# A change to a kernel

A Trainium2 kernel in raw Bass. Each change is traced through the code before it is run; then its result is given, and at the end why.

## The inputs

From the reference program:

~~~python
kernel_name = 'mk_vit_tower_d1_tok_img512_r4_83a207'
~~~

The reference program's inputs, by name, type and shape:

~~~text
x: float32 [64, 3, 112, 112]
L0_tok_W_patch: float32 [768, 128]
L0_tok_b_patch: float32 [128]
L0_tok_pos_embed: float32 [1, 49, 128]
L0_tok_W_coord: float32 [128, 8]
L0_tok_b_coord: float32 [8]
L0_tok_W_spinor: float32 [128, 4]
L0_tok_b_spinor: float32 [4]
L0_tok_W_embed: float32 [8, 128]
L0_tok_b_embed: float32 [128]
L0_tok_ln_gamma: float32 [128]
L0_tok_ln_beta: float32 [128]
L0_tok_W_out: float32 [128, 128]
L0_tok_b_out: float32 [128]
L0_attn_Lambda_re: float32 [128, 64]
L0_attn_Lambda_im: float32 [128, 64]
L0_attn_P: float32 [128, 64, 2]
L0_attn_B: float32 [128, 64, 2]
L0_attn_C: float32 [128, 64, 2]
L0_attn_D: float32 [128]
L0_attn_log_step: float32 [128]
L0_ffn_gate_w: float32 [8, 128]
L0_ffn_gate_b: float32 [8]
L0_ffn_sw1: float32 [2, 512, 128]
L0_ffn_sb1: float32 [2, 512]
L0_ffn_sw2: float32 [2, 128, 512]
L0_ffn_sb2: float32 [2, 128]
L0_ffn_rw1: float32 [8, 512, 128]
L0_ffn_rb1: float32 [8, 512]
L0_ffn_rw2: float32 [8, 128, 512]
L0_ffn_rb2: float32 [8, 128]
~~~

## The kernel

This version passes the check below. Parts that the changes do not touch are left out, as marked.

~~~python
from contextlib import ExitStack
import concourse.bass as bass
from concourse import mybir
F32 = mybir.dt.float32
F32R = mybir.dt.float32r
F16 = mybir.dt.float16
BF16 = mybir.dt.bfloat16
I32 = mybir.dt.int32
U32 = mybir.dt.uint32
ALU = mybir.AluOpType
ACT = mybir.ActivationFunctionType
AX = mybir.AxisListType
B, C, IMG, P = 64, 3, 112, 16
NH = IMG // P
L = NH * NH
D = 128
DC, DS = 8, 4
N = 64
F = 512
FO = F // 128
NS, E = 2, 8
NX = NS + E
T = B * L
PAIR = 2 * L
NPAIR = B // 2
GP = 4
GT = GP * PAIR
NG = T // GT
TILES = 4
TI = B // TILES
TR = TI * NH
HR = TR // 2
KT = C * 2
HP = D // 2
CH = HP // TILES
CONV_H = 16
CONVS = D // CONV_H
HB = 4
HALF = HB // 2
W_OUT = 3
W_CONV = 12
W_END = 17
LN_EPS = 1e-5
KIND = 8
BLK = 256
NB = (2 * T + E * (BLK - 1)) // BLK
SLOTS = NB * BLK
TILES_OF = BLK // 128
NQ = SLOTS // 128
NSH = NG * NS
RW = FO + F + FO * D + D
NJ = NPAIR * 2
JG = 16
NCNT = (T + BLK - 1) // BLK
AHEAD = 4
WB = 3
RKS = 4
LEAD = 6
EVERY = 3
ORDER = list(range(LEAD))
# ... lines 61 to 64 left out
AT = {n: q for q, n in enumerate(ORDER)}
NU = len(ORDER)
S_EXP = 2
S_TURN = 3
# ... lines 69 to 71 left out
NV = V_B1 + NX * FO
def tower(nc, x, W_patch, b_patch, pos_embed, W_coord, b_coord, W_spinor, b_spinor, W_embed, b_embed,
# ... lines 74 to 76 left out
    with ctx:
        base = (nc.sbuf_base + 31) // 32 * 32
        end = {}
        def place(name, shape, region, dt=F32):
            size = 2 if dt in (F16, BF16) else 4
            for n in shape[1:]:
                size *= n
            at = end[region]
            end[region] = (at + size + 31) // 32 * 32
            return nc.alloc_sbuf_tensor_at(name, shape, dt, offset=at)
        def region(name, start, size):
            end[name] = start
            return start + size
        def sem(name):
            return ctx.enter_context(nc.semaphore(name))
        at = base
        SA, SB_, SC, SH = 2 * NX * F * 8, PAIR * D * 4, 2 * NX * F * 4, NPAIR * D * 4
# ... lines 94 to 97 left out
        at = region("h", at, SH)
# ... lines 99 to 164 left out
        shiftby = place("shiftby", [PAIR, E], "y")
        ownsum = place("ownsum", [1, NB], "y")
        ownint = place("ownint", [1, NB], "y", I32)
        pos = place("pos", [PAIR, 2, NPAIR], "y")
        posi = place("posi", [PAIR, NJ], "y", I32)
# ... lines 170 to 175 left out
        flag = place("flag", [128, NQ], "y")
        take = place("take", [128, NQ], "y", U32)
        srcf = place("srcf", [128, NQ], "y")
        give = place("give", [128, NQ], "y", U32)
        st2 = place("st2", [PAIR, NPAIR, 6], "y")
        mv2 = place("mv2", [PAIR, NPAIR, 2], "y")
        rs2 = place("rs2", [PAIR, NPAIR], "y")
        sf2 = place("sf2", [PAIR, NPAIR], "y")
        assert end["y"] <= end["b"], (end["y"], end["b"])
        xg = [place(f"xg{i}", [128, TILES_OF, D], "x") for i in range(AHEAD)]
        x32 = [place(f"x32{i}", [D, BLK], "x") for i in range(2)]
        og = [place(f"og{i}", [128, TILES_OF, D], "x") for i in range(2)]
        ymx = [place(f"ymx{i}", [PAIR, GP, D], "x") for i in range(4)]
        assert end["x"] <= end["u"] + SH, (end["x"], end["u"])
        Vr = place("Vr", [128, HP, KIND], "b1")
        Vq = place("Vq", [128, HP, KIND], "b1")
        VR = place("VR", [128, CH, 2 * KIND], "b1")
        VQ = place("VQ", [128, CH, 2 * KIND], "b1")
# ... lines 194 to 197 left out
        RT = place("RT", [128, CH, L], "b1")
        QT = place("QT", [128, CH, L], "b1")
# ... lines 200 to 210 left out
        ym = [place(f"ymg{i}", [PAIR, GP, D], "g") for i in range(4)]
        ym = [(ym if c % 2 == 0 else ymx)[c // 2] for c in range(NG)]
        more = place("more", [PAIR, E, NCNT], "g")
        owner = place("owner", [1, NB, E], "g")
        assert end["g"] <= base_h, (end["g"], base_h)
        h = place("h", [PAIR, NPAIR, D], "h")
# ... lines 217 to 243 left out
        k0 = place("k0", [PAIR, 2 * GP], "k")
        none = place("none", [PAIR, 2 * GP], "k")
        ones = place("ones", [1, PAIR], "k", F32R)
        bhi = place("bhi", [1, 2, D], "k", F32R)
        blo = place("blo", [1, 2, D], "k", F32R)
        ksb = place("ksb", [L, D], "k")
        rev = place("rev", [PAIR, E], "k")
        assert end["k"] <= nc.sbuf_usable_end, (end["k"], nc.sbuf_usable_end)
        kpad = nc.dram_tensor("kpad", [HB, 2 * L, D // HB], F32).ap()
        yd = nc.dram_tensor("yd", [T, D], F32).ap()
        rd = nc.dram_tensor("rd", [2 * T + SLOTS, D], F32).ap()
        bank = [ctx.enter_context(nc.psum_tensor(f"bank{i}", [128, 512], F32)) for i in range(8)]
        ld_par, ld_tok, ld_vec, ld_wp = sem("ld_par"), sem("ld_tok"), sem("ld_vec"), sem("ld_wp")
        ld_x = [sem(f"ld_x{c}") for c in range(C)]
        ld_raw, ld_skip, ld_zero, ld_zero0 = sem("ld_raw"), sem("ld_skip"), sem("ld_zero"), sem("ld_zero0")
        ld_rbb = sem("ld_rbb")
        ld_toep = [sem(f"ld_toep{i}") for i in range(HB)]
        ld_w = [sem(f"ld_w{i}") for i in range(WB)]
        gathered = [sem(f"gathered{i}") for i in range(AHEAD)]
        scattered = [sem(f"scattered{i}") for i in range(2)]
        ld_r = [sem(f"ld_r{i}") for i in range(RKS)]
        st_zero, st_k, st_out = sem("st_zero"), sem("st_k"), [sem(f"st_out{i}") for i in range(2)]
        st_y = sem("st_y")
        lsrep_ready, par_T, ls_T, vec_T = sem("lsrep_ready"), sem("par_T"), sem("ls_T"), sem("vec_T")
        wcT_ready, wce_T, tok_const, s2_ready = sem("wcT_ready"), sem("wce_T"), sem("tok_const"), sem("s2_ready")
        zero_ready, coef_ready, pool_const = sem("zero_ready"), sem("coef_ready"), sem("pool_const")
        bias_ready = sem("bias_ready")
        b_ready, sq_ready, rec_ready, q_ready = (sem(n) for n in ("b_ready", "sq_ready", "rec_ready", "q_ready"))
        cauchy_done, kf_ready, kf_T, kk_ready, at_ready, k_T, k_ready = (sem(n) for n in (
            "cauchy_done", "kf_ready", "kf_T", "kk_ready", "at_ready", "k_T", "k_ready"))
        tp_done = [sem(f"tp_done{i}") for i in range(2)]
        tp_copied = [sem(f"tp_copied{i}") for i in range(2)]
        x_sorted = [sem(f"x_sorted{c}") for c in range(C)]
        proj_done, xT_ready, a_done, mani_read, xtok_ready, xtok_used, xn_ready = (
            [sem(f"{n}{i}") for i in range(2)] for n in
            ("proj_done", "xT_ready", "a_done", "mani_read", "xtok_ready", "xtok_used", "xn_ready"))
        xnT_done, xnT_ready, wout_done, h_ready, u_ready = (
            [sem(f"{n}{i}") for i in range(2)] for n in
# ... lines 282 to 292 left out
        acc_ready, sum_T, h_added = sem("acc_ready"), sem("sum_T"), sem("h_added")
        tin_done, x_ready, og_ready = (sem(n) for n in ("tin_done", "x_ready", "og_ready"))
        scl_ready, out_ready = sem("scl_ready"), sem("out_ready")
        block = ctx.enter_context(nc.Block())
        def weights(i):
            if i < NS:
                return ws1[:, i, 0, :]
            if i < NX:
                return tab[:, i - NS, FO:FO + F]
            if i < NX + NS:
                return ws2[:, i - NX, :]
            return tab[:, i - NX - NS, FO + F:FO + F + FO * D]
        def shared_at(q):
            return 0 <= q < NU and ORDER[q] < NSH
        def routed_at(q):
            return 0 <= q < NU and ORDER[q] >= NSH
        def width(q):
            return GT if ORDER[q] < NSH else BLK
        def bias1(n, o):
            if n < NSH:
                at = V_B1 + FO * (n % NS) + o
                return vcol[:, at:at + 1]
            return wb[(n - NSH) % WB][:, o:o + 1]
        def tokens(c):
            return bass.ds(GT * c, GT)
        def rows(v):
            return v.unsqueeze(0)
        def y32(c):
            return yf[:, tokens(c)]
        def over_l(v, k):
            return v[:, bass.ds(CH * k, CH)].unsqueeze(2).broadcast_to([128, CH, L])
        def cauchy_b(engine, ops, k):
            ops.tensor_tensor(bT[:, :, :], over_l(s2, k), tan2[:, :].unsqueeze(1).broadcast_to([128, CH, L]), ALU.mult)
            engine.drain()
            ops.tensor_tensor(bT[:, :, :], bT[:, :, :], over_l(par[:, 7, :], k), ALU.subtract).then_inc(b_ready, 1)
        def conv_weights(i):
            return W_CONV + i * (W_END - W_CONV) // CONVS
        def conv_channel(i):
            return (i * CONV_H + D // 2) % D
        def pairs(k, half):
            return bass.ds(2 * GP * k + GP * half, GP)
        @block.sync
        def _(sp_):
            def load_x(k, c):
                src = x[bass.ds(TI * k, TI), c].rearrange("b (p i) w -> b p (i w)", p=NH)
                sp_.dma_start(Xc[c][:, :], src).then_inc(ld_x[c], 16)
            def load(dst, src, s):
                sp_.dma_start(dst, src).then_inc(s, 16)
# ... lines 341 to 369 left out
            def zero_block(b, lo, hi, s):
                src = kpad[lo:hi, L:2 * L, :].rearrange("b l h -> b (l h)").unsqueeze(0).broadcast_to([L, hi - lo, L * D // HB])
                dst = Tt[b * L:(b + 1) * L, lo:hi, b * L:(b + 1) * L, :].rearrange("m b l h -> m b (l h)")
                sp_.dma_start(dst, src).then_inc(s, 16)
            def toeplitz(block):
                for b in range(2):
                    src = bass.AP(kpad.tensor, block * 2 * L * (D // HB), [[D // HB, L], [1, L * D // HB]])
                    dst = Tt[b * L:(b + 1) * L, block, (1 - b) * L:(2 - b) * L, :].rearrange("m l h -> m (l h)")
                    sp_.dma_start(dst, src).then_inc(ld_toep[block], 16)
# ... lines 379 to 386 left out
            zero_block(0, 0, HALF, ld_zero0)
            for block in range(HALF):
                toeplitz(block)
            for half in range(2):
                sp_.wait_ge(proj_done[half], TILES)
            sp_.dma_start(rbb[:, :, :], rb2.unsqueeze(0).broadcast_to([128, E, D])).then_inc(ld_rbb, 16)
            def store_y(c):
                sp_.wait_ge(y_ready[c % 2], c // 2 + 1)
                dst_ = yd.rearrange("(i p) d -> i p d", p=NPAIR)[:, GP * c:GP * (c + 1), :]
                sp_.dma_start(dst_, ym[c][:, :, :]).then_inc(st_y, 16)
            def load_weights(i):
                e = sp_.value_load(ownint[0:1, i:i + 1], min_val=0, max_val=E - 1)
                if i >= WB:
                    sp_.wait_ge(og_ready, i - WB + 1)
                sp_.dma_start(wb[i % WB][:, :], tab[:, bass.ds(e, 1), :].rearrange("p e f -> p (e f)")).then_inc(ld_w[i % WB], 16)
            def load_routed(c):
                if c == 0:
                    for i in range(2):
                        sp_.wait_ge(scattered[i], 16 * TILES_OF * (NB // 2))
                if c >= RKS:
                    sp_.wait_ge(out_ready, c - RKS + 1)
                part = rd[0:2 * T, :].rearrange("(i p k) d -> i p k d", p=NPAIR, k=2)[:, GP * c:GP * (c + 1), :, :]
                sp_.dma_start(rk[c % RKS][:, :, :, :], part).then_inc(ld_r[c % RKS], 16)
            def store(c):
                sp_.wait_ge(out_ready, c + 1)
                dst_ = out.rearrange("b l d -> (b l) d")[GT * c:GT * (c + 1), :].rearrange("(p i) d -> i p d", p=GP)
                sp_.dma_start(dst_, osb[c % 2][:, :, :]).then_inc(st_out[c % 2], 16)
            for c in range(NG):
                store_y(c)
            sp_.wait_ge(own_ready, 1)
            sp_.wait_ge(w_hi, 2 * NX)
            sp_.wait_ge(biases_in, 1)
            for i in range(NB):
                load_weights(i)
            for c in range(RKS):
                load_routed(c)
            for c in range(NG):
# ... lines 424 to 429 left out
        def _(pool):
            def load(dst, src):
                pool.dma_start(dst, src).then_inc(ld_vec, 16)
            load(prow[:, :], pos_embed[0])
            for at, src in ((V_BPATCH, rows(b_patch)), (V_GAMMA, rows(ln_gamma)), (V_BETA, rows(ln_beta)), (V_RB2, rb2),
                            (V_SB2, sb2), (V_B1, sb1.rearrange("e (o p) -> (e o) p", p=128)),
                            (V_B1 + NS * FO, rb1.rearrange("e (o p) -> (e o) p", p=128))):
                load(vrows[at:at + src.shape[0], :], src)
            load(wcrow[:, :], W_coord)
            load(gwrow[:, :], gate_w)
# ... lines 440 to 449 left out
            nc.gpsimd.memset(mhalf[:, :], -0.5).then_inc(pool_const, 1)
            pool.wait_ge(pool_const, 1)
            def inv_std(i, n):
                nc.gpsimd.tensor_tensor(rstd[i][:, 0:n], mv[i][:, 0:n, 1], eps[:, 0:n], ALU.add)
                pool.drain()
                return nc.gpsimd.tensor_tensor(rstd[i][:, 0:n], rstd[i][:, 0:n], mhalf[:, 0:n], ALU.pow)
            def shifts(i, n):
                pool.drain()
                nc.gpsimd.tensor_tensor(shift[:, 0:n], mv[i][:, 0:n, 0], rstd[i][:, 0:n], ALU.mult)
                pool.drain()
                return nc.gpsimd.tensor_tensor(shift[:, 0:n], none[:, 0:n], shift[:, 0:n], ALU.subtract)
            for k in range(TILES + 1):
                if k < TILES:
                    if k == 0:
                        pool.wait_ge(coef_ready, 1)
                    else:
                        pool.wait_ge(cauchy_done, k)
                    for b in range(2):
                        part, cols, turn = slice(64 * b, 64 * b + 64), slice(KIND * b, KIND * (b + 1)), slice(CH * k, CH * (k + 1))
                        nc.gpsimd.tensor_copy(VR[part, :, cols], Vr[part, turn, :])
                        nc.gpsimd.tensor_copy(VQ[part, :, cols], Vq[part, turn, :])
                        pool.drain()
                    pool.wait_ge(rec_ready, k + 1)
                    nc.gpsimd.tensor_tensor(RT[:, :, :], dT[:, :, :], over_l(a1, k), ALU.mult)
                    nc.gpsimd.tensor_tensor(QT[:, :, :], dT[:, :, :], bT[:, :, :], ALU.mult).then_inc(q_ready, 1)
                if k >= 1:
                    pool.wait_ge(stats_ready[1], k)
                    inv_std(1, 2 * GP)
                    shifts(1, 2 * GP).then_inc(rstd_ready[1], 1)
                if k < TILES - 1:
                    pool.drain()
                    cauchy_b(pool, nc.gpsimd, k + 1)
                if k < TILES:
                    pool.wait_ge(stats_ready[0], k + 1)
                    inv_std(0, 2 * GP).then_inc(rstd_ready[0], 1)
            G = nc.gpsimd
            pool.wait_ge(conv_done, 1)
            G.iota(colf[:, :], [[1, 128]], base=0, channel_multiplier=0, allow_small_or_imprecise_dtypes=True)
            G.iota(pidf[:, :], [[0, 1]], base=0, channel_multiplier=1, allow_small_or_imprecise_dtypes=True)
            G.iota(step256[:, :], [[BLK, NCNT]], base=0, channel_multiplier=0, allow_small_or_imprecise_dtypes=True)
            G.iota(idf[:, :], [[1, NPAIR]], base=-(T // 2), channel_multiplier=NPAIR, allow_small_or_imprecise_dtypes=True)
            G.iota(dump[:, :], [[128, NQ]], base=T, channel_multiplier=1, allow_small_or_imprecise_dtypes=True)
            G.iota(rowof[:, :, :], [[1, 128], [0, JG]], base=0, channel_multiplier=0, allow_small_or_imprecise_dtypes=True)
            G.memset(nothing[:, :], 0.0)
            G.memset(keep[:, :, 1:NPAIR + 1], 1.0)
            G.memset(keep[:, :, 0:1], 0.0)
            G.memset(allone[:, :], 1.0).then_inc(sort_const, 1)
            for c in range(NG // 2):
                pool.wait_ge(stats2, 2 * (c + 1))
                cols = slice(2 * GP * c, 2 * GP * (c + 1))
                G.tensor_tensor(rs2[:, cols], mv2[:, cols, 1], eps[:, :], ALU.add)
                pool.drain()
                G.tensor_tensor(rs2[:, cols], rs2[:, cols], mhalf[:, :], ALU.pow)
                pool.drain()
                G.tensor_tensor(sf2[:, cols], mv2[:, cols, 0], rs2[:, cols], ALU.mult)
                pool.drain()
                G.tensor_tensor(sf2[:, cols], none[:, :], sf2[:, cols], ALU.subtract).then_inc(rstd2, 1)
            def gather(i):
                if i >= AHEAD:
                    pool.wait_ge(tin_done, i - AHEAD + 1)
                for t in range(TILES_OF):
                    at = TILES_OF * i + t
                    G.indirect_dma_start(out=xg[i % AHEAD][:, t, :], out_offset=None, in_=yd[:, :],
                                         in_offset=bass.IndirectOffsetOnAxis(ap=take[:, at:at + 1], axis=0)).then_inc(gathered[i % AHEAD], 16)
            def scatter(i):
                pool.wait_ge(og_ready, i + 1)
                for t in range(TILES_OF):
                    at = TILES_OF * i + t
                    G.indirect_dma_start(out=rd[:, :], out_offset=bass.IndirectOffsetOnAxis(ap=give[:, at:at + 1], axis=0),
                                         in_=og[i % 2][:, t, :], in_offset=None).then_inc(scattered[i % 2], 16)
            pool.wait_ge(idx_ready, 1)
            pool.wait_ge(st_y, 16 * NG)
            for i in range(AHEAD):
                gather(i)
            for i in range(NB):
                if i + AHEAD < NB:
                    gather(i + AHEAD)
                scatter(i)
        @block.scalar
        def _(act):
            act.dma_start(ident[:, :], c_ident).then_inc(ld_par, 16)
            for dst, src in ((praw, P_), (braw, B_), (craw, C_)):
                act.dma_start(dst[:, :, :], src.rearrange("(a b) n t -> a (b n) t", b=2)).then_inc(ld_par, 16)
            for dst, src in ((lre, Lambda_re), (lim, Lambda_im)):
                act.dma_start(dst[:, :], src.rearrange("(a b) n -> a (b n)", b=2)).then_inc(ld_par, 16)
            def copy_patches(k, t):
                for i, (lo, hi) in enumerate(((0, 4), (4, NH))):
                    act.wait_ge(tp_done[i], KT * k + t + 1)
                    nc.scalar.copy(patchT[:, t, lo:hi, :].rearrange("p w r -> p (w r)"),
                                   bank[i][:, 0:(hi - lo) * TR]).then_inc(tp_copied[i], 1)
            def keep_sums(k):
                act.wait_ge(kf_T, k + 1)
                nc.scalar.copy(kk[:, bass.ds(2 * CH * k, 2 * CH), :].rearrange("p (c two) v -> p c (two v)", two=2),
                               bank[3][0:L, :].rearrange("p (c v) -> p c v", v=32)[:, :, 0:2 * KIND]).then_inc(kk_ready, 1)
            def sort_pixels(k, c):
                act.wait_ge(ld_x[c], 16 * (k + 1))
                nc.scalar.copy(Xr[c][:, :, :, :].rearrange("r w i j -> r i w j"),
                               Xc[c][:, :].rearrange("r (i w j) -> r i w j", i=P, w=NH)).then_inc(x_sorted[c], 1)
            def back(k, half):
                act.wait_ge(xnT_done[half], k + 1)
                nc.scalar.activation(xnT[half][:, :], bank[7 - half][:, 0:GT], ACT.Identity, scale=vcol[:, V_GAMMA:V_GAMMA + 1],
                                     bias=vcol[:, V_BETA:V_BETA + 1]).then_inc(xnT_ready[half], 1)
            def back_out(k, half):
                act.wait_ge(wout_done[half], k + 1)
                nc.scalar.copy(h[:, pairs(k, half), :].rearrange("p g d -> p (g d)"), bank[4 + half][0:PAIR, :]).then_inc(h_ready[half], 1)
            def conv_input(k, half):
                act.wait_ge(rstd_ready[1], k + 1)
                for g in range(GP):
                    n = GP * half + g
                    last = nc.scalar.activation(u[:, 2 * GP * k + n, :], h[:, 2 * GP * k + n, :], ACT.Identity,
                                                scale=rstd[1][:, n:n + 1], bias=shift[:, n:n + 1])
                last.then_inc(u_ready[half], 1)
            def tile(k, first, more):
                for t in range(KT):
                    copy_patches(k, t)
                    if t == 0 and not first:
                        keep_sums(k - 1)
                    if t == (1 if first else 2):
                        act.wait_ge(b_ready, k + 1)
                        nc.scalar.activation(dT[:, :, :], bT[:, :, :], ACT.Square).then_inc(sq_ready, 1)
# ... lines 570 to 595 left out
            def high_weights(lo, hi):
                for i in range(lo, hi):
                    act.wait_ge(w_T, i + 1)
                    nc.scalar.copy(weights(i), bank[i % 3][:, :]).then_inc(w_hi, 1)
# ... lines 600 to 619 left out
            def norm(c):
                act.wait_ge(rstd2, c // 2 + 1)
                for g in range(GP):
                    p = GP * c + g
                    last = nc.scalar.activation(ym[c][:, g, :], h[:, p, :], ACT.Identity, scale=rs2[:, p:p + 1], bias=sf2[:, p:p + 1])
                last.then_inc(y_ready[c % 2], 1)
            def keep_y(c):
                act.wait_ge(y_T, c + 1)
                nc.scalar.copy(y32(c), bank[5 + (c + 1) % 2][:, 0:GT]).then_inc(y_in, 1)
            def high_y(c):
                act.wait_ge(y_in, c + 1)
                nc.scalar.copy(yh[:, tokens(c)], y32(c)).then_inc(yh_ready, 1)
            def gelu(q):
                n = ORDER[q]
                for o in range(FO):
                    act.wait_ge(up_done, FO * q + o + 1)
                    if o == 0 and q >= 2:
                        act.wait_ge(down_done, q - 1)
                    nc.scalar.activation(gf[q % 2][:, o, 0:width(q)], bank[o][:, 0:width(q)], ACT.Gelu, bias=bias1(n, o)).then_inc(act_done, 1)
            def total(c):
                act.wait_ge(down_done, AT[NS * c + NS - 1] + 1)
                if c >= 1:
                    act.wait_ge(sum_T, c)
                nc.scalar.activation(acc[:, :], bank[4][:, 0:GT], ACT.Identity, bias=sb2s[:, 0:1]).then_inc(acc_ready, 1)
            def scale_routed(c):
                act.wait_ge(ld_r[c % RKS], 16 * (c // RKS + 1))
                if c >= 2:
                    act.wait_ge(out_ready, c - 1)
                for g in range(GP):
                    p = GP * c + g
                    last = nc.scalar.mul(scl[c % 2][:, g, :], rk[c % RKS][:, g, 0, :], cwk[:, 0, p:p + 1])
                last.then_inc(scl_ready, 1)
# ... lines 652 to 680 left out
        def _(dve):
            V = nc.vector
# ... lines 683 to 691 left out
            def cauchy_r(k):
                dve.wait_ge(sq_ready, k + 1)
                V.tensor_tensor(dT[:, :, :], dT[:, :, :], over_l(a2, k), ALU.add)
                dve.drain()
                V.reciprocal(dT[:, :, :], dT[:, :, :]).then_inc(rec_ready, 1)
            def token_stats(i, at, src):
                for g in range(GP):
                    V.bn_stats(st[i][:, at + g, :], src(g))
                dve.drain()
                for g in range(GP):
                    last = V.bn_aggr(mv[i][:, at + g, :], st[i][:, at + g, :])
                return last
            def evacuate_x(k, half, first):
                dve.wait_ge(proj_done[half], k + 1)
                if not first:
                    dve.wait_ge(a_done[half], k)
                V.tensor_tensor(xT[half][:, :].rearrange("p (b h w) -> p b h w", b=HR // NH, h=NH),
                                bank[2 + half][:, 0:GT].rearrange("p (w b h) -> p b h w", w=NH, h=NH),
                                posb[:, :].rearrange("p (h w) -> p h w", h=NH).unsqueeze(1).broadcast_to([D, HR // NH, NH, NH]),
                                ALU.add).then_inc(xT_ready[half], 1)
            def spinors(k):
                dve.wait_ge(a_done[1], k + 1)
                V.tensor_tensor(sp[:, :, :], bank[7][0:PAIR, GT:GT + 2 * GP * DS].rearrange("p (g s) -> p g s", s=DS),
                                bsp[:, :].unsqueeze(1).broadcast_to([PAIR, 2 * GP, DS]), ALU.add)
                dve.drain()
                V.tensor_tensor(sp[:, :, :], sp[:, :, :], sp[:, :, :], ALU.mult)
                dve.drain()
                V.tensor_reduce(k0[:, :], sp[:, :, :], AX.X, ALU.add)
                dve.drain()
            def enhance(k, half):
                dve.wait_ge(xtok_ready[half], k + 1)
                for g in range(GP):
                    last = V.scalar_tensor_tensor(xe[half][:, g, :], bank[4 + half][0:PAIR, g * D:(g + 1) * D],
                                                  k0[:, GP * half + g:GP * half + g + 1], xtok[half][:, g, :], ALU.mult, ALU.add)
                last.then_inc(xtok_used[half], 1)
                dve.drain()
                last = token_stats(0, GP * half, lambda g: xe[half][:, g, :])
                if half == 1:
                    last.then_inc(stats_ready[0], 1)
            def first_norm(k):
                dve.wait_ge(rstd_ready[0], k + 1)
                for half in range(2):
                    for g in range(GP):
                        n = GP * half + g
                        last = V.tensor_scalar(xe[half][:, g, :], xe[half][:, g, :], mv[0][:, n, 0:1], rstd[0][:, n:n + 1],
                                               ALU.subtract, ALU.mult)
                    last.then_inc(xn_ready[half], 1)
            def output_stats(k, half):
                dve.wait_ge(h_ready[half], k + 1)
                last = token_stats(1, GP * half, lambda g: h[:, 2 * GP * k + GP * half + g, :])
                if half == 1:
                    last.then_inc(stats_ready[1], 1)
            r00, i00, r01, i01, r10, i10, r11, i11 = (kk[:, :, i] for i in range(KIND))
            t = [kt[:, i, :] for i in range(12)]
            def tt(o, a, b, op):
                V.tensor_tensor(t[o], a, b, op)
            def root_products():
                dve.wait_ge(kk_ready, TILES)
                tt(0, r01, r10, ALU.mult); tt(1, i01, i10, ALU.mult); tt(2, r01, i10, ALU.mult); tt(3, i01, r10, ALU.mult)
                V.tensor_scalar(t[4], r11, 1.0, None, ALU.add); tt(5, i11, i11, ALU.mult)
                dve.drain()
                tt(6, t[0], t[1], ALU.subtract); tt(7, t[2], t[3], ALU.add); tt(8, t[4], t[4], ALU.mult)
                dve.drain()
# ... lines 755 to 768 left out
            def low_weights(lo, hi):
                for i in range(lo, hi):
                    dve.wait_ge(w_hi, i + 1)
                    V.tensor_tensor(ws1[:, i, 1, :], bank[i % 3][:, :], weights(i).bitcast(F32), ALU.subtract).then_inc(w_lo, 1)
            def expert_biases():
                V.tensor_copy(tab[:, :, 0:FO], vcol[:, V_B1 + FO * NS:V_B1 + FO * NX].rearrange("p (e o) -> p e o", o=FO))
                dve.wait_ge(ld_rbb, 16)
                V.tensor_copy(tab[:, :, FO + F + FO * D:RW], rbb[:, :, :]).then_inc(biases_in, 1)
# ... lines 777 to 808 left out
            V.tensor_copy(Vq[:, :, 0:KIND:2], Vr[:, :, 1:KIND:2])
            V.tensor_scalar(Vq[:, :, 1:KIND:2], Vr[:, :, 0:KIND:2], -1.0, None, ALU.mult).then_inc(coef_ready, 1)
            dve.wait_ge(vec_T, 1)
            dve.wait_ge(ld_vec, 16 * 12)
# ... lines 813 to 848 left out
            def second_stats(c):
                for g in range(GP):
                    V.bn_stats(st2[:, GP * c + g, :], h[:, GP * c + g, :])
                dve.drain()
                for g in range(GP):
                    last = V.bn_aggr(mv2[:, GP * c + g, :], st2[:, GP * c + g, :])
                last.then_inc(stats2, 1)
            def low_y(c):
                dve.wait_ge(yh_ready, c + 1)
                dve.wait_ge(gate_done, c + 1)
                V.tensor_tensor(yl[:, tokens(c)], y32(c), yh[:, tokens(c)].bitcast(F32), ALU.subtract).then_inc(yl_ready, 1)
            def norm(c):
                dve.wait_ge(rstd2, c // 2 + 1)
                for g in range(GP):
                    p = GP * c + g
                    last = V.tensor_scalar(ym[c][:, g, :], h[:, p, :], mv2[:, p, 0:1], rs2[:, p:p + 1], ALU.subtract, ALU.mult)
                last.then_inc(y_ready[c % 2], 1)
            def add_shared(c):
                dve.wait_ge(sum_T, c + 1)
                part = h[:, GP * c:GP * (c + 1), :]
                V.tensor_tensor(part, part, bank[5][0:PAIR, :].rearrange("p (g d) -> p g d", g=GP), ALU.add).then_inc(h_added, 1)
            def wide(v):
                return v.unsqueeze(2).broadcast_to([PAIR, NPAIR, E])
            def pick(k, values):
                V.tensor_reduce(tops[:, k, :], values[:, :, :], AX.X, ALU.max)
                dve.drain()
                V.tensor_tensor(eq[:, :, :], values[:, :, :], wide(tops[:, k, :]), ALU.is_equal)
                dve.drain()
                V.tensor_tensor(tie[:, :, :], eq[:, :, :], rev[:, :].unsqueeze(1).broadcast_to([PAIR, NPAIR, E]), ALU.mult)
                dve.drain()
                V.tensor_reduce(red[:, :], tie[:, :, :], AX.X, ALU.max)
                dve.drain()
                V.tensor_tensor(hots[:, k, :, :], tie[:, :, :], wide(red[:, :]), ALU.is_equal)
                dve.drain()
# ... lines 883 to 904 left out
            def shares():
                dve.wait_ge(exp_ready, 1)
                V.tensor_reduce(red[:, :], pr[:, :, :], AX.X, ALU.add)
                dve.drain()
                V.reciprocal(red[:, :], red[:, :])
                dve.drain()
                V.tensor_tensor(cwk[:, :, :], cwk[:, :, :], red[:, :].unsqueeze(1).broadcast_to([PAIR, 2, NPAIR]), ALU.mult)
            def sort_places():
# ... lines 913 to 922 left out
                V.tensor_tensor(blocks[:, :], bupto[:, :], blocks[:, :], ALU.subtract)
                V.tensor_tensor(owner[:, :, :], colf[0:1, 0:NB].unsqueeze(2).broadcast_to([1, NB, E]),
                                bupto[0:1, :].unsqueeze(1).broadcast_to([1, NB, E]), ALU.is_ge)
                dve.drain()
                V.tensor_scalar(shiftby[:, :], blocks[:, :], float(BLK), None, ALU.mult)
                V.tensor_reduce(ownsum[:, :], owner[:, :, :], AX.X, ALU.add)
                dve.drain()
                V.tensor_tensor(ranks[:, :, :], bank[7][0:PAIR, 256:512].rearrange("t (e p) -> t e p", e=E),
                                shiftby[:, :].unsqueeze(2).broadcast_to([PAIR, E, NPAIR]), ALU.add).then_inc(rank_read, 1)
                V.tensor_scalar(ownint[:, :], ownsum[:, :], float(E - 1), None, ALU.min).then_inc(own_ready, 1)
                dve.drain()
                for k, to in enumerate((eq, tie)):
# ... lines 935 to 940 left out
                dve.drain()
                V.tensor_scalar(posq[:, :], posi[:, :], 7, None, ALU.logical_shift_right)
                V.tensor_scalar(posi[:, :], posi[:, :], 127, None, ALU.bitwise_and)
                dve.drain()
                V.tensor_copy(qh[:, :], posq[:, :])
                V.tensor_copy(rh[:, :], posi[:, :])
                dve.drain()
            def one_hots(g):
                b, js = g % 2, slice(JG * g, JG * (g + 1))
                if g >= 2:
                    dve.wait_ge(inv_T, g - 1)
                V.tensor_tensor(Bm[b][:, :, :], rowof[:, :, :], rh[:, js].unsqueeze(1).broadcast_to([PAIR, 128, JG]), ALU.is_equal)
                V.tensor_tensor(Am[b][:, :, :], rowof[:, 0:NQ, :], qh[:, js].unsqueeze(1).broadcast_to([PAIR, NQ, JG]), ALU.is_equal)
                dve.drain()
                ids = idh[:, JG * (g % 2):JG * (g % 2 + 1)]
                V.tensor_tensor(Av[b][:, :, :], Am[b][:, :, :], ids.unsqueeze(1).broadcast_to([PAIR, NQ, JG]), ALU.mult).then_inc(hot_ready, 1)
            def slot_tokens():
# ... lines 958 to 960 left out
                V.tensor_tensor(who[:, :], inv[:, 0, :], inv[:, 1, :], ALU.add)
                V.tensor_scalar(inv[:, 1, :], inv[:, 1, :], 0.0, None, ALU.not_equal)
                dve.drain()
                V.tensor_scalar(flag[:, :], who[:, :], 0.0, None, ALU.is_gt)
                V.scalar_tensor_tensor(inv[:, 0, :], who[:, :], 0.0, dump[:, :], ALU.is_equal, ALU.mult)
                dve.drain()
                V.scalar_tensor_tensor(srcf[:, :], who[:, :], float(T // 2), flag[:, :], ALU.add, ALU.subtract)
                V.tensor_tensor(inv[:, 0, :], inv[:, 0, :], inv[:, 1, :], ALU.add)
                dve.drain()
                V.tensor_copy(take[:, :], srcf[:, :])
                V.scalar_tensor_tensor(give[:, :], srcf[:, :], 2.0, inv[:, 0, :], ALU.mult, ALU.add).then_inc(idx_ready, 1)
            def keep_x(i):
                dve.wait_ge(tin_done, i + 1)
                if i >= 2:
                    dve.wait_ge(up_done, FO * (AT[NSH + i - 2] + 1))
                V.tensor_copy(x32[i % 2][:, :], bank[6][:, 0:BLK]).then_inc(x_ready, 1)
            def rows_out(i):
                dve.wait_ge(down_done, AT[NSH + i] + 1)
                if i >= 2:
                    dve.wait_ge(scattered[i % 2], 16 * TILES_OF * (i // 2))
                V.tensor_tensor(og[i % 2][:, :, :], bank[7][:, 0:BLK].rearrange("p (t d) -> p t d", d=D),
                                wb[i % WB][:, FO + F + FO * D:RW].unsqueeze(1).broadcast_to([128, TILES_OF, D]), ALU.add).then_inc(og_ready, 1)
            def combine(c):
                dve.wait_ge(ld_r[c % RKS], 16 * (c // RKS + 1))
                for g in range(GP):
                    p = GP * c + g
                    V.scalar_tensor_tensor(h[:, p, :], rk[c % RKS][:, g, 1, :], cwk[:, 1, p:p + 1], h[:, p, :], ALU.mult, ALU.add)
                dve.drain()
                dve.wait_ge(scl_ready, c + 1)
                if c >= 2:
                    dve.wait_ge(st_out[c % 2], 16 * (c // 2))
                V.tensor_tensor(osb[c % 2][:, :, :], h[:, GP * c:GP * (c + 1), :], scl[c % 2][:, :, :], ALU.add).then_inc(out_ready, 1)
            for c in range(4):
                second_stats(c)
            norm(1)
            for c in range(4, 6):
                second_stats(c)
            norm(3)
# ... lines 999 to 1001 left out
            dve.wait_ge(sort_const, 1)
            V.tensor_scalar(low[:, :], colf[:, 0:PAIR], pidf[0:PAIR, 0:1], None, ALU.is_gt)
            V.scalar_tensor_tensor(idh[:, :], idf[:, :], 0.0, idf[:, :], ALU.is_ge, ALU.add).then_inc(sort_tables, 1)
            norm(7)
# ... lines 1006 to 1008 left out
            for q in range(NU):
# ... lines 1010 to 1013 left out
                if q == AT[NSH] - 1:
                    keep_x(0)
                if routed_at(q + 1) and ORDER[q + 1] - NSH < NB - 1:
                    keep_x(ORDER[q + 1] - NSH + 1)
                for c in range(2, NG):
# ... lines 1019 to 1039 left out
        def _(pe):
            MM, TP = nc.tensor.matmul, nc.tensor.transpose
            def to_columns(dst, src):
                rows_ = src.shape[0]
                return TP(dst, src, ident[0:rows_, 0:rows_])
# ... lines 1045 to 1064 left out
            def project(k, t, first):
                for i in range(2):
                    pe.wait_ge(tp_copied[i], KT * k + t + 1)
                if t == 0 and not first:
                    pe.wait_ge(xtok_ready[1], k)
                    pe.wait_ge(kk_ready, k)
                for half in range(2):
                    last = MM(bank[2 + half][:, 0:GT], Wp[:, t, :], patchT[:, t, :, half * HR:(half + 1) * HR],
                              start=t == 0, stop=t == KT - 1)
                    if t == KT - 1:
                        last.then_inc(proj_done[half], 1)
            def add_bias(dst, i):
                for n, part in enumerate((bhi, blo)):
                    MM(dst[0:PAIR, :], ones[:, :], part[:, i, :].unsqueeze(1).broadcast_to([1, GP, D]), start=n == 0, stop=False)
            def embed(k, half, first):
# ... lines 1080 to 1084 left out
                for g in range(GP):
                    tok = xT[half][:, g * PAIR:(g + 1) * PAIR]
                    MM(bank[4 + half][0:PAIR, g * D:(g + 1) * D], tok, wce[:, :], start=False, stop=g == GP - 1)
                    at = GT + DS * (GP * half + g)
                    MM(bank[7][0:PAIR, at:at + DS], tok, wsp[:, :], start=True, stop=True)
                    last = TP(bank[6 - 4 * half][0:PAIR, g * D:(g + 1) * D], tok, ident[:, :])
                last.then_inc(a_done[half], 1)
            def cauchy(k):
                pe.wait_ge(q_ready, k + 1)
                for i in range(CH):
                    group, quarter = i // 4, i % 4
                    dst = bank[3][32 * quarter:32 * quarter + 2 * KIND, group * L:(group + 1) * L]
                    MM(dst, VR[:, i, :], RT[:, i, :], start=True, stop=False, tile_position=(0, 32 * quarter))
                    last = MM(dst, VQ[:, i, :], QT[:, i, :], start=False, stop=True, tile_position=(0, 32 * quarter))
                last.then_inc(cauchy_done, 1)
            def transpose_sums(k):
                for group in range(CH // 4):
                    last = to_columns(bank[3][0:L, group * 128:(group + 1) * 128], kf[:, group * L:(group + 1) * L])
                last.then_inc(kf_T, 1)
            def transpose_norm(k, half):
                pe.wait_ge(xn_ready[half], k + 1)
                if half == 1:
                    pe.wait_ge(xtok_ready[0], k + 1)
                for g in range(GP):
                    last = to_columns(bank[7 - half][:, g * PAIR:(g + 1) * PAIR], xe[half][:, g, :])
                last.then_inc(xnT_done[half], 1)
            def project_out(k, half):
                pe.wait_ge(xnT_ready[half], k + 1)
                pe.wait_ge(xtok_used[half], k + 1)
                add_bias(bank[4 + half], 1)
                for g in range(GP):
                    last = MM(bank[4 + half][0:PAIR, g * D:(g + 1) * D], xnT[half][:, g * PAIR:(g + 1) * PAIR], wout[:, :],
                              start=False, stop=g == GP - 1)
                last.then_inc(wout_done[half], 1)
# ... lines 1119 to 1152 left out
            def transpose_weights(lo, hi):
                for i in range(lo, hi):
                    if i >= 3:
                        pe.wait_ge(w_hi, i - 2)
                    if 3 <= i < NS + 3:
                        pe.wait_ge(w_lo, i - 2)
                    for o in range(FO):
                        src = raw1[:, i * FO + o, :] if i < NX else raw2[:, i - NX, o * 128:(o + 1) * 128]
                        last = to_columns(bank[i % 3][:, o * 128:(o + 1) * 128], src)
                    last.then_inc(w_T, 1)
            def convolve(i):
                block, at = divmod(conv_channel(i), D // HB)
                if at == 0:
                    pe.wait_ge(ld_toep[block], 32)
                if i == CONVS // 2:
# ... lines 1168 to 1170 left out
                for c in range(CONV_H):
                    slot, quarter = c // 4, c % 4
                    last = MM(bank[3 + 4 * (i % 2)][quarter * NPAIR:(quarter + 1) * NPAIR, slot * PAIR:(slot + 1) * PAIR],
                              u[:, :, conv_channel(i) + c], Tt[:, block, :, at + c], start=True, stop=True,
                              tile_position=(0, quarter * NPAIR))
                last.then_inc(conv_done, 1)
            def transpose_conv(i):
                pe.wait_ge(conv_copied, i + 1)
                if i >= 3:
                    pe.wait_ge(conv_read, i - 2)
                for slot in range(4):
                    last = to_columns(bank[4 + i % 3][0:PAIR, slot * 128:(slot + 1) * 128], cv[i % 2][:, slot * PAIR:(slot + 1) * PAIR])
                last.then_inc(conv_T, 1)
# ... lines 1184 to 1210 left out
            def transpose_y(c):
                pe.wait_ge(y_ready[c % 2], c // 2 + 1)
                if c == 0:
                    pe.wait_ge(conv_read, CONVS)
                if c >= 2:
                    pe.wait_ge(y_in, c - 1)
                for g in range(GP):
                    last = to_columns(bank[5 + (c + 1) % 2][:, g * PAIR:(g + 1) * PAIR], ym[c][:, g, :])
                last.then_inc(y_T, 1)
            def gate(c):
                pe.wait_ge(y_in, c + 1)
                for g in range(GP):
                    p = GP * c + g
                    last = MM(bank[7][0:PAIR, p * E:(p + 1) * E], y32(c)[:, g * PAIR:(g + 1) * PAIR], gwT[:, :], start=True, stop=True)
                last.then_inc(gate_done, 1)
            def three(dst_, hi_w, lo_w, hi_x, lo_x, start, stop):
                MM(dst_, hi_w, hi_x, start=start, stop=False)
                MM(dst_, hi_w, lo_x, start=False, stop=False)
                return MM(dst_, lo_w, hi_x, start=False, stop=stop)
            def up(q):
                n = ORDER[q]
                i, c = n - NSH, n // NS
                if n < NSH:
                    pe.wait_ge(yl_ready, c + 1)
                else:
                    pe.wait_ge(x_ready, i + 1)
                    pe.wait_ge(ld_w[i % WB], 16 * (i // WB + 1))
                for o in range(FO):
# ... lines 1239 to 1241 left out
                    if n < NSH:
                        last = three(bank[o][:, 0:GT], ws1[:, n % NS, 0, part], ws1[:, n % NS, 1, part], yh[:, tokens(c)], yl[:, tokens(c)],
                                     True, True)
                    else:
                        last = MM(bank[o][:, 0:BLK], wb[i % WB][:, FO + o * 128:FO + (o + 1) * 128], x32[i % 2][:, :], start=True, stop=True)
                    last.then_inc(up_done, 1)
            def down_shared(q):
                n = ORDER[q]
                begin, last_ = n % NS == 0, n % NS == NS - 1
                if begin and n >= NS:
                    pe.wait_ge(acc_ready, n // NS)
                for o in range(FO):
                    pe.wait_ge(act_done, FO * q + o + 1)
                    last = MM(bank[4][:, 0:GT], ws2[:, n % NS, o * D:(o + 1) * D], gf[q % 2][:, o, :], start=begin and o == 0,
                              stop=last_ and o == FO - 1)
                last.then_inc(down_done, 1)
            def down_routed(q):
                i = ORDER[q] - NSH
                if i >= 1:
                    pe.wait_ge(og_ready, i)
                else:
                    pe.wait_ge(rank_read, 1)
                pe.wait_ge(act_done, FO * (q + 1))
                for t in range(TILES_OF):
                    for o in range(FO):
                        last = MM(bank[7][:, D * t:D * (t + 1)], gf[q % 2][:, o, 128 * t:128 * (t + 1)], wb[i % WB][:, FO + F + o * D:FO + F + (o + 1) * D],
                                  start=o == 0, stop=o == FO - 1)
                last.then_inc(down_done, 1)
            def transpose_sum(c):
                pe.wait_ge(acc_ready, c + 1)
                if c >= 1:
                    pe.wait_ge(h_added, c)
                for g in range(GP):
                    last = TP(bank[5][0:PAIR, g * D:(g + 1) * D], acc[:, g * PAIR:(g + 1) * PAIR], ident[:, :])
                last.then_inc(sum_T, 1)
            def count_places():
                pe.wait_ge(sel_ready, 1)
                pe.wait_ge(sort_tables, 1)
                MM(bank[7][0:PAIR, 0:E], allone[:, :], cum[:, :, NPAIR], start=True, stop=True)
                MM(bank[7][0:PAIR, 256:512], low[:, :], sel[:, :, :].rearrange("t e p -> t (e p)"), start=True, stop=False)
                MM(bank[7][0:PAIR, 256:512], allone[:, :], cum[:, :, 0:NPAIR], start=False, stop=True).then_inc(rank_T, 1)
            def invert(g):
                pe.wait_ge(hot_ready, g + 1)
                b, k = g % 2, g // 2
                for j in range(JG):
                    last = MM(bank[6][:, NQ * k:NQ * (k + 1)], Bm[b][:, :, j], Av[b][:, :, j],
                              start=b == 0 and j == 0, stop=b == 1 and j == JG - 1)
                last.then_inc(inv_T, 1)
            def transpose_in(i):
                pe.wait_ge(gathered[i % AHEAD], 16 * TILES_OF * (i // AHEAD + 1))
                if i == 0:
                    pe.wait_ge(idx_ready, 1)
                if i >= 1:
                    pe.wait_ge(x_ready, i)
                for t in range(TILES_OF):
                    last = TP(bank[6][:, 128 * t:128 * (t + 1)], xg[i % AHEAD][:, t, :], ident[:, :])
                last.then_inc(tin_done, 1)
            for c in range(NG):
                transpose_y(c)
                if c >= 1:
                    gate(c - 1)
            gate(NG - 1)
            pe.wait_ge(w_hi, 2 * NX)
            pe.wait_ge(w_lo, NS)
            up(0)
            for q in range(NU):
                if S_TURN <= q < S_TURN + 2:
                    invert(2 * (q - S_TURN))
# ... lines 1310 to 1314 left out
                if q == 0:
                    count_places()
                if routed_at(q + 1) and ORDER[q + 1] - NSH < NB - 1:
                    transpose_in(ORDER[q + 1] - NSH + 1)
                if shared_at(q):
                    down_shared(q)
                else:
                    down_routed(q)
                if shared_at(q - 1) and ORDER[q - 1] % NS == NS - 1:
# ... lines 1324 to 1326 left out
_INS = ["x", "L0_tok_W_patch", "L0_tok_b_patch", "L0_tok_pos_embed", "L0_tok_W_coord", "L0_tok_b_coord",
# ... lines 1328 to 1332 left out
def kernel(**inputs):
# ... lines 1334 to 1340 left out
    tan = _np.tan(_np.pi * n / L)
    angle = 2 * _np.pi * (n[:, None] * n[None, ::-1] % L) / L
    tables = {
        "ident": _np.eye(128, dtype=_np.float32),
# ... lines 1345 to 1351 left out
    for name, a in arrays.items():
        args.append(nc.dram_tensor(name, a.shape, _mybir.dt.from_np(a.dtype), kind="ExternalInput").ap())
    args.append(nc.dram_tensor("out", (B, L, D), _mybir.dt.float32, kind="ExternalOutput").ap())
# ... lines 1355 to 1358 left out
~~~

## The check

Each version is built for the chip and then run in the instruction-level simulator with its race detector on. The run must end, and the outputs must be finite and agree with the reference within bounds. A version can fail by a data race, a semaphore race, a deadlock, NaN or inf, wrong values, a read of memory that it has not written, or a refusal by the build. The simulator fills memory that was never written with NaN and refuses most reads of bytes that still belong to an earlier tile.

## Change 1, to the kernel above

~~~diff
--- before.py
+++ after.py
@@ -259,8 +259,8 @@
         ld_rbb = sem("ld_rbb")
         ld_toep = [sem(f"ld_toep{i}") for i in range(HB)]
         ld_w = [sem(f"ld_w{i}") for i in range(WB)]
-        gathered = [sem(f"gathered{i}") for i in range(AHEAD)]
-        scattered = [sem(f"scattered{i}") for i in range(2)]
+        gathered = [[sem(f"gathered{i}_{t}") for t in range(TILES_OF)] for i in range(AHEAD)]
+        scattered = [[sem(f"scattered{i}_{t}") for t in range(TILES_OF)] for i in range(2)]
         ld_r = [sem(f"ld_r{i}") for i in range(RKS)]
         st_zero, st_k, st_out = sem("st_zero"), sem("st_k"), [sem(f"st_out{i}") for i in range(2)]
         st_y = sem("st_y")
@@ -402,7 +402,8 @@
             def load_routed(c):
                 if c == 0:
                     for i in range(2):
-                        sp_.wait_ge(scattered[i], 16 * TILES_OF * (NB // 2))
+                        for t in range(TILES_OF):
+                            sp_.wait_ge(scattered[i][t], 16 * (NB // 2))
                 if c >= RKS:
                     sp_.wait_ge(out_ready, c - RKS + 1)
                 part = rd[0:2 * T, :].rearrange("(i p k) d -> i p k d", p=NPAIR, k=2)[:, GP * c:GP * (c + 1), :, :]
@@ -504,27 +505,42 @@
                 G.tensor_tensor(sf2[:, cols], mv2[:, cols, 0], rs2[:, cols], ALU.mult)
                 pool.drain()
                 G.tensor_tensor(sf2[:, cols], none[:, :], sf2[:, cols], ALU.subtract).then_inc(rstd2, 1)
-            def gather(i):
-                if i >= AHEAD:
-                    pool.wait_ge(tin_done, i - AHEAD + 1)
-                for t in range(TILES_OF):
-                    at = TILES_OF * i + t
-                    G.indirect_dma_start(out=xg[i % AHEAD][:, t, :], out_offset=None, in_=yd[:, :],
-                                         in_offset=bass.IndirectOffsetOnAxis(ap=take[:, at:at + 1], axis=0)).then_inc(gathered[i % AHEAD], 16)
-            def scatter(i):
-                pool.wait_ge(og_ready, i + 1)
-                for t in range(TILES_OF):
-                    at = TILES_OF * i + t
-                    G.indirect_dma_start(out=rd[:, :], out_offset=bass.IndirectOffsetOnAxis(ap=give[:, at:at + 1], axis=0),
-                                         in_=og[i % 2][:, t, :], in_offset=None).then_inc(scattered[i % 2], 16)
+            def gather_landed(i, t):
+                pool.wait_ge(gathered[i % AHEAD][t], 16 * (i // AHEAD + 1))
+            def scatter_landed(i, t):
+                pool.wait_ge(scattered[i % 2][t], 16 * (i // 2 + 1))
+            def gather(i, t):
+                at = TILES_OF * i + t
+                G.indirect_dma_start(out=xg[i % AHEAD][:, t, :], out_offset=None, in_=yd[:, :],
+                                     in_offset=bass.IndirectOffsetOnAxis(ap=take[:, at:at + 1], axis=0)).then_inc(gathered[i % AHEAD][t], 16)
+            def scatter(i, t):
+                at = TILES_OF * i + t
+                G.indirect_dma_start(out=rd[:, :], out_offset=bass.IndirectOffsetOnAxis(ap=give[:, at:at + 1], axis=0),
+                                     in_=og[i % 2][:, t, :], in_offset=None).then_inc(scattered[i % 2][t], 16)
             pool.wait_ge(idx_ready, 1)
             pool.wait_ge(st_y, 16 * NG)
             for i in range(AHEAD):
-                gather(i)
+                for t in range(TILES_OF):
+                    if i >= 1:
+                        gather_landed(i - 1, t)
+                    gather(i, t)
             for i in range(NB):
-                if i + AHEAD < NB:
-                    gather(i + AHEAD)
-                scatter(i)
+                for t in range(TILES_OF):
+                    if i + AHEAD < NB:
+                        if t == 0:
+                            pool.wait_ge(tin_done, i + 1)
+                        if i == 0:
+                            gather_landed(AHEAD - 1, t)
+                        else:
+                            scatter_landed(i - 1, t)
+                        gather(i + AHEAD, t)
+                pool.wait_ge(og_ready, i + 1)
+                for t in range(TILES_OF):
+                    if i + AHEAD < NB:
+                        gather_landed(i + AHEAD, t)
+                    elif i >= 1:
+                        scatter_landed(i - 1, t)
+                    scatter(i, t)
         @block.scalar
         def _(act):
             act.dma_start(ident[:, :], c_ident).then_inc(ld_par, 16)
@@ -977,7 +993,8 @@
             def rows_out(i):
                 dve.wait_ge(down_done, AT[NSH + i] + 1)
                 if i >= 2:
-                    dve.wait_ge(scattered[i % 2], 16 * TILES_OF * (i // 2))
+                    for t in range(TILES_OF):
+                        dve.wait_ge(scattered[i % 2][t], 16 * (i // 2))
                 V.tensor_tensor(og[i % 2][:, :, :], bank[7][:, 0:BLK].rearrange("p (t d) -> p t d", d=D),
                                 wb[i % WB][:, FO + F + FO * D:RW].unsqueeze(1).broadcast_to([128, TILES_OF, D]), ALU.add).then_inc(og_ready, 1)
             def combine(c):
@@ -1288,7 +1305,8 @@
                               start=b == 0 and j == 0, stop=b == 1 and j == JG - 1)
                 last.then_inc(inv_T, 1)
             def transpose_in(i):
-                pe.wait_ge(gathered[i % AHEAD], 16 * TILES_OF * (i // AHEAD + 1))
+                for t in range(TILES_OF):
+                    pe.wait_ge(gathered[i % AHEAD][t], 16 * (i // AHEAD + 1))
                 if i == 0:
                     pe.wait_ge(idx_ready, 1)
                 if i >= 1:
~~~

### Trace

1. The diff, in order.
 - Declarations: `gathered` becomes 4 x 2 semaphores named `gathered{i}_{t}`, and `scattered` becomes 2 x 2 named `scattered{i}_{t}`. That is 12 where there were 6.
 - `load_routed`: for `c == 0`, SP waits on four semaphores at `16 * (NB // 2)`.
 - Pool: `gather` and `scatter` take `(i, t)`. The `tin_done` and `og_ready` waits move to the loop, and `gather_landed`/`scatter_landed` waits are added before most of the DMAs.
 - `rows_out`: DVE waits on `scattered[i % 2][t]` for both `t`.
 - `transpose_in`: PE waits on `gathered[i % AHEAD][t]` for both `t`.
 - No buffer, bank, shape or index column changes.

2. Constants. L = 49, T = 64·49 = 3136, PAIR = 98, GT = 392, NG = 8. NB = (6272 + 8·255)//256 = 8312//256 = 32. TILES_OF = 2, SLOTS = 8192, NQ = 64. NB is even, so each `og` slot gets 16 scatters per tile.

3. Declarations. Do six more semaphores exceed the chip's budget? The Trainium skill's overview gives 256 per NeuronCore; some of these are reserved. The printed declarations add up to roughly a hundred, with lines 282 to 292 left out. Those eleven lines would have to hold a great many names for six more to matter. The new names are distinct because of the `_{t}` suffix. Nothing printed points to a refusal.

4. Does every printed user index two levels? The users are `load_routed`, the Pool helpers, `rows_out` and `transpose_in`, and each one now writes `[..][t]`. Bodies left out elsewhere might name these lists, but no printed line shows it. In the vector block `t` is also the list `[kt[:, i, :] for i in range(12)]`, which `tt` reads. Does the new loop overwrite it? `for t in range(TILES_OF)` sits inside `def rows_out`, so `t` is local there. In `transpose_in` and `load_routed` it is local as well, and in the Pool block the helpers take `t` as a parameter.

5. Pool prologue, by hand.
 - i=0: gather(0,0) and gather(0,1) issue with no wait.
 - i=1: wait `gathered[0][0]` >= 16·(0//4+1) = 16, gather(1,0), wait `gathered[0][1]` >= 16, gather(1,1).
 - i=2 and i=3 wait on slots 1 and 2 in the same way.
 Each awaited DMA was issued earlier on Pool and depends on no engine instruction after issue. `pool.wait_ge(idx_ready, 1)` and `pool.wait_ge(st_y, 16 * NG)` still precede the first gather, so `take` and `yd` have been written. No wait here can stall for ever.

6. Main loop, first trip, i=0. 0+4 < 32, so t=0 waits `tin_done` >= 1, then `gathered[3][0]` >= 16·(3//4+1) = 16, and issues gather(4,0) into `xg[0][:, 0, :]`. t=1 waits `gathered[3][1]` >= 16 and issues gather(4,1). Then comes `og_ready` >= 1. Then `gathered[0][0]` >= 16·(4//4+1) = 32 and scatter(0,0), and the same for t=1. The old gather(4) waited `tin_done` at 4−4+1 = 1, so the threshold agrees.

7. Is `xg[0][:, 1, :]` protected, given that `tin_done` is waited only at t=0? Pool issues in order, so gather(4,1) issues after that wait too. `tin_done` is incremented by the last `TP` of `transpose_in`. The Trainium skill's TensorE page says matmuls start and end in program order, so both tiles of `xg[0]` have been read by then. The reuse is ordered.

8. Middle trip, i=13. Wait `tin_done` >= 14, then `scattered[12%2=0][0]` >= 16·(6+1) = 112. Scatters 0, 2, ..., 12 are seven increments of 16, so 112 is reached exactly when scatter(12,0) lands. gather(17,0) follows, then t=1 likewise. Next `og_ready` >= 14, then `gathered[1][t]` >= 16·(17//4+1) = 80. Gathers 1, 5, 9, 13, 17 are five, giving 80. Scatter(13,t) follows.

9. The seam. i=27: 31 < 32, so the gather branch runs for 31. Scatter(27,t) waits `gathered[3][t]` >= 16·(7+1) = 128, and gathers 3, 7, ..., 31 are eight. i=28: no gather remains; `elif i >= 1` waits `scattered[27%2=1][t]` >= 16·(13+1) = 224, where odd scatters 1 to 27 are fourteen. i=31: `scattered[0][t]` >= 16·(15+1) = 256, where even scatters 0 to 30 are sixteen. Every threshold is reachable.

10. Can the new Pool blocking close a cycle with DVE and PE? PE's `transpose_in(i)` needs gathers of i, and DVE's `rows_out(i)` needs scatters of i−2. At trip i Pool needs `tin_done` >= i+1 and `og_ready` >= i+1, the same two thresholds in the same order as the old `gather(i + AHEAD)` then `scatter(i)`. The additional waits are only on Pool's own earlier DMAs, whose completion needs no engine. For example, `rows_out(2)` needs scatter(0), issued at trip 0 with nothing from trip 2 before it. Lines of the main PE and DVE loops are left out, but no engine edge was added that they could turn into a cycle.

11. Semaphore races on `gathered`. Can an increment of gather(4,t) meet PE's wait at 16 for gather(0,t)? gather(4,0) issues after `tin_done` >= 1, which follows PE's waits in `transpose_in(0)`. At most one gather is outstanding per semaphore beyond what its readers have passed. Pool's own wait at 16 on slot 0 comes in the prologue, before gather(4). The skill's DMA page warns against two in-flight DMAs sharing one semaphore; here tiles t=0 and t=1 have separate ones, so that hazard becomes narrower.

12. The same for `scattered`. `rows_out(i)` waits 16·(i//2): i=2 gives 16 for scatter(0,t), i=31 gives 240 for scatter 29, the fifteenth odd one. scatter(i,t) issues after `og_ready` >= i+1, which `rows_out(i)` raises after its waits, so no later increment can satisfy the wait early. Pool's `scatter_landed(i-1, t)` comes before scatter(i+1) in Pool order. Each wait has one set of increments that meets it.

13. `load_routed(0)`: SP waits 16·16 = 256 on all four semaphores, which covers all 64 scatter DMAs before `rd[0:2 * T, :]` is read. The old wait was 512 on each of two; the total is the same. Later `load_routed(c)` calls follow in SP order.

14. Data hazards on `og`: `rows_out(i)` overwrites both halves of `og[i % 2]` only after both `t` waits, so each half's scatter has read it. The scatter's source is covered by `og_ready` >= i+1, which Pool now waits for once before both tiles. Index columns remain `TILES_OF * i + t`, reaching 63 in an `NQ` = 64 table.

15. Weighing: thresholds, loop ends, scopes and ordering all close. The riskiest new access is the refill `gather(i + AHEAD, 1)` into `xg`, whose `tin_done` wait is written only under `if t == 0`; `pool.wait_ge(tin_done, i + 1)` earlier on the same queue closes it. What remains is the left-out lines. The forecast is that the check is passed.

Verdict before the run: it passes the check (chance of passing: 95 in 100).

### Result

The version passed the check. It also gave the right result on a Trainium2 chip.

## Why change 1 passed

A near version failed with a semaphore race:

~~~text
SemaphoreRace: Pool (I-1069) waits for semaphore $119 gathered0 >= 16, which can be met by Pool (I-1063) (incremented it to 16) and also by Pool (I-1066) (incremented it to 32): on hardware the wait may pass after either.
~~~

From that version to this one (the hunks that bear on the fault; 3 others are left out):

~~~diff
--- before.py
+++ after.py
@@ -260,6 +260,6 @@
         ld_toep = [sem(f"ld_toep{i}") for i in range(HB)]
         ld_w = [sem(f"ld_w{i}") for i in range(WB)]
-        gathered = [sem(f"gathered{i}") for i in range(AHEAD)]
-        scattered = [sem(f"scattered{i}") for i in range(2)]
+        gathered = [[sem(f"gathered{i}_{t}") for t in range(TILES_OF)] for i in range(AHEAD)]
+        scattered = [[sem(f"scattered{i}_{t}") for t in range(TILES_OF)] for i in range(2)]
         ld_r = [sem(f"ld_r{i}") for i in range(RKS)]
         st_zero, st_k, st_out = sem("st_zero"), sem("st_k"), [sem(f"st_out{i}") for i in range(2)]
@@ -505,16 +506,16 @@
                 pool.drain()
                 G.tensor_tensor(sf2[:, cols], none[:, :], sf2[:, cols], ALU.subtract).then_inc(rstd2, 1)
-            def gather_landed(i, n):
-                pool.wait_ge(gathered[i % AHEAD], 16 * (TILES_OF * (i // AHEAD) + n))
-            def scatter_landed(i, n):
-                pool.wait_ge(scattered[i % 2], 16 * (TILES_OF * (i // 2) + n))
+            def gather_landed(i, t):
+                pool.wait_ge(gathered[i % AHEAD][t], 16 * (i // AHEAD + 1))
+            def scatter_landed(i, t):
+                pool.wait_ge(scattered[i % 2][t], 16 * (i // 2 + 1))
             def gather(i, t):
                 at = TILES_OF * i + t
                 G.indirect_dma_start(out=xg[i % AHEAD][:, t, :], out_offset=None, in_=yd[:, :],
-                                     in_offset=bass.IndirectOffsetOnAxis(ap=take[:, at:at + 1], axis=0)).then_inc(gathered[i % AHEAD], 16)
+                                     in_offset=bass.IndirectOffsetOnAxis(ap=take[:, at:at + 1], axis=0)).then_inc(gathered[i % AHEAD][t], 16)
             def scatter(i, t):
                 at = TILES_OF * i + t
                 G.indirect_dma_start(out=rd[:, :], out_offset=bass.IndirectOffsetOnAxis(ap=give[:, at:at + 1], axis=0),
-                                     in_=og[i % 2][:, t, :], in_offset=None).then_inc(scattered[i % 2], 16)
+                                     in_=og[i % 2][:, t, :], in_offset=None).then_inc(scattered[i % 2][t], 16)
             pool.wait_ge(idx_ready, 1)
             pool.wait_ge(st_y, 16 * NG)
@@ -522,5 +523,5 @@
                 for t in range(TILES_OF):
                     if i >= 1:
-                        gather_landed(i - 1, t + 1)
+                        gather_landed(i - 1, t)
                     gather(i, t)
             for i in range(NB):
@@ -530,14 +531,14 @@
                             pool.wait_ge(tin_done, i + 1)
                         if i == 0:
-                            gather_landed(AHEAD - 1, t + 1)
+                            gather_landed(AHEAD - 1, t)
                         else:
-                            scatter_landed(i - 1, t + 1)
+                            scatter_landed(i - 1, t)
                         gather(i + AHEAD, t)
                 pool.wait_ge(og_ready, i + 1)
                 for t in range(TILES_OF):
                     if i + AHEAD < NB:
-                        gather_landed(i + AHEAD, t + 1)
+                        gather_landed(i + AHEAD, t)
                     elif i >= 1:
-                        scatter_landed(i - 1, t + 1)
+                        scatter_landed(i - 1, t)
                     scatter(i, t)
         @block.scalar
~~~

The easiest place to break is a wait on one tile's DMA while the sibling tile's DMA is still in flight. In the prologue, at i=1, Pool waits in `gather_landed(0, 0)` before it issues gather(1,0), and when that wait begins gather(0,0) and gather(0,1) may both be running.

In the near version both incremented the single `gathered0`, and the wait was `16 * (TILES_OF * (i // AHEAD) + n)` = 16 for n = 1. The message shows this: Pool I-1069 waits for `gathered0 >= 16`, which I-1063 (to 16) or I-1066 (to 32) can meet. Those are likely gather(0,0) and gather(0,1).

Here `gathered = [[sem(f"gathered{i}_{t}") for t in range(TILES_OF)] for i in range(AHEAD)]` gives each tile its own count, so 16 on `gathered0_0` comes only from gather(0,0). `scattered` is split likewise; its race in the near version was not run.

The rule is in the message. The Trainium skill's DMA page agrees: two DMAs in flight on one semaphore can fill the count early, because up to 16 engines finish independently.

Reuse stays ordered. gather(4,t) follows `pool.wait_ge(tin_done, i + 1)`, hence PE's waits on slot 0, and scatter(i,t) follows `og_ready`, hence DVE's waits.

The trace in hindsight. The forecast was right. Step 11 decided it: "here tiles t=0 and t=1 have separate ones"; step 12 carried the same to `scattered`. Recounted, the thresholds hold: 112 and 80 at i=13, 128 at i=27, 224 at i=28, 256 at i=31, and 256 in `load_routed`.

Step 11's "At most one gather is outstanding per semaphore beyond what its readers have passed" is sound. Step 15 misplaced the risk: it names the `tin_done` refill as "the riskiest new access", but the old `gather` also waited once before both tiles, and the near version's failure lay in the per-tile waits.

Steps 3, 4 and 10 leaned partly on left-out lines; the pass settles the semaphore count, other users and the deadlock question for the simulator, and the given chip result was also right.

To carry over. When waits are added for individual DMAs among several in flight, check whether another DMA's increments on the same semaphore can reach the threshold first; where several DMAs share a semaphore and none is issued after another has landed or after the wait, no count on that semaphore below their full total shows that a given one has landed.
